# A change to a kernel

A Trainium2 kernel in raw Bass. Each change is traced through the code before it is run; then its result is given, and at the end why.

## The inputs

From the reference program:

~~~python
kernel_name = 'mk_gnn_resnorm_d1_gnn_r8_15c3ff'
~~~

The reference program's inputs, by name, type and shape:

~~~text
x: float32 [1250, 768]
src: int32 [41250]
dst: int32 [41250]
edge_weight1: float32 [41250, 1]
L0_gnn_W_ah: float32 [768, 768]
L0_gnn_b_ah: float32 [768]
L0_gnn_W0: float32 [768, 768]
L0_gnn_a_src0: float32 [4, 192]
L0_gnn_a_dst0: float32 [4, 192]
L0_gnn_b0: float32 [768]
L0_gnn_W1: float32 [768, 768]
L0_gnn_a_src1: float32 [4, 192]
L0_gnn_a_dst1: float32 [4, 192]
L0_gnn_b1: float32 [768]
L0_gnn_W2: float32 [768, 768]
L0_gnn_a_src2: float32 [4, 192]
L0_gnn_a_dst2: float32 [4, 192]
L0_gnn_b2: float32 [768]
L0_gnn_W_out: float32 [2304, 768]
L0_gnn_b_out: float32 [768]
~~~

## The kernel

This version passes the check below. Parts that the changes do not touch are left out, as marked.

~~~python
from contextlib import ExitStack
import concourse.bass as bass
from concourse import mybir
N, D = 1250, 768
LAYERS, HEADS = 3, 4
C = D // HEADS
EDGES = 41250
SLOPE = 0.2
EPS = 1e-05
PT = 125
NT = N // PT
KP = 128
KT = D // KP
LH = LAYERS * HEADS
WD = 12
NW = -(-N // WD)
NP = NW * WD
# ... lines 18 to 28 left out
GE = 33
# ... lines 30 to 32 left out
BATCHES = [(0, 4, 4), (4, 8, 12), (12, 20, 24), (24, 32, 40), (40, 52, 60), (60, 76, 84), (84, 96, NW)]
WIDEST = max(z - a for a, m, z in BATCHES)
ONES = 3
# ... lines 36 to 41 stand in the diff
GROUPS = [(g, min(4, NT - g)) for g in range(0, NT, 4)]
X1_ORDER = [(m, 0) for m in range(KT)] + [(m, g) for m in range(KT) for g in (1, 2)]
X1_STEPS = KT * len(X1_ORDER)
HALF = D // 2
LAST = ((0, BANK), (BANK, D))
HW = C + 1
# ... lines 48 to 66 stand in the diff
XSLOTS = 2
VSLOTS = 3
NOBODY = -3.0e38
ROWS16 = (slice(0, 112), slice(112, PT))
# ... lines 71 to 85 left out
def gnn_program(nc, x, xT_rows, dst, edges, W_ah, b_ah, W_all, a_all, b_all, W_out, b_out, out):
    f32, f32r, f16, bf16 = mybir.dt.float32, mybir.dt.float32r, mybir.dt.float16, mybir.dt.bfloat16
# ... lines 88 to 91 left out
    as_dram = nc.dram_tensor("as_dram", (LH, N), f32).ap()
    u_dram = nc.dram_tensor("u_dram", (2 * LH, N), f32).ap()
    xs_dram = nc.dram_tensor("xs_dram", (NT, KP, OK, PT), f32).ap()
    with ExitStack() as ctx:
        def sb(name, shape, dt=f32):
# ... lines 97 to 103 left out
        R_CNT = region("R_CNT", 6304)
        R_W = region("R_W", 11440)
        R_X1 = region("R_X1", 7504)
        R_XIN = region("R_XIN", 7616)
        R_MASK = region("R_MASK", 6256)
        R_HOUT = region("R_HOUT", 2 * D)
        R_ROWS = region("R_ROWS", OK * D - 6256 - 2 * D)
        R_EXP = region("R_EXP", 5000)
        assert at["R_W"] == at["R_CNT"] + 4 * 6304
        assert at["R_ROWS"] == at["R_MASK"] + 4 * (6256 + 2 * D)
        def rounded(name, region, start, shape):
            return nc.alloc_sbuf_tensor_at(name, [128, *shape], f32r, offset=at[region] + 4 * start)
        def view(region, start, rows, shape, dt=f32):
            size = 1
            for s in shape:
                size *= s
            words = size * (2 if dt in (f16, bf16, u16) else 4) // 4
            v = region[0:rows, start:start + words]
            if dt != f32:
                v = v.bitcast(dt)
            names = "abcd"[:len(shape)]
            if len(shape) > 1:
                v = v.rearrange(f"p ({' '.join(names)}) -> p {' '.join(names)}",
                                **dict(zip(names[1:], shape[1:])))
            return v, start + words
        cntT, _ = view(R_CNT, 0, PT, (NT, NP), u16)
        mask, _ = view(R_MASK, 0, PT, (NT, N), bf16)
# ... lines 131 to 145 left out
        x1T, _ = view(R_X1, 0, KP, (KT, N))
        x1_lo = rounded("x1_lo", "R_X1", 0, (KT, N))
# ... lines 148 to 168 left out
        win_at, o = view(R_EXP, o, KP, (NW,))
        Wa, o = view(R_EXP, o, KP, (2, C), bf16)
        key_e, o = view(R_EXP, o, KP, (2 * CPW * WIDEST,))
        key_room = (key_e, key_j, key_t)
        e8_more, o = view(R_EXP, o, KP, (1, MORE_CPW, 2), i32)
        keys_more, o = view(R_EXP, o, KP, (1, 2 * MORE_CPW), f16)
# ... lines 175 to 193 stand in the diff
        expo, _ = view(R_EXP, o, PT, (XSLOTS, N))
        uB1, o = view(R_X1, 0, KP, (2, N))
        uB = [uB0, uB1]
        masked2, o = view(R_X1, o, PT, (TAKEN, N), bf16)
        uT2, o = view(R_X1, o, 2 * LH, (N,))
        z2, o = view(R_X1, o, PT, (2, NT, LH))
        amax_late, _ = view(R_X1, o, PT, (NT,))
        att, o = view(R_XIN, 0, PT, (NT, 2 * C))
        xsT, _ = view(R_XIN, o, KP, (PK, N))
# ... lines 203 to 205 left out
        xs_first, _ = view(R_EXP, 0, KP, (OK, PT))
# ... lines 207 to 210 left out
        xres, _ = view(R_W, 9832, PT, (2, D))
        yt, o = view(R_EXP, 2504, PT, (2, D))
        boB, _ = view(R_EXP, o, PT, (D,))
        yo, _ = view(R_XIN, 4512, PT, (2, D))
        h_outs, _ = view(R_HOUT, 0, 128, (2, D))
        h_out = h_outs[0:PT]
        ident = sb("ident", [128, 128])
        ident16 = sb("ident16", [128, 128], f16)
# ... lines 219 to 225 stand in the diff
        b_ah_sb = sb("b_ah_sb", [KP, KT])
        b_all_sb = sb("b_all_sb", [KP, OK])
# ... lines 228 to 238 left out
        ps = ctx.enter_context(nc.psum_tensor("ps", [128, 8 * BANK], f32))
        bank = lambda b: ps[:, b * BANK:(b + 1) * BANK]
# ... lines 241 to 243 left out
        names = """edges_in small_in consts_made edges_f reach_sb reachT_ps ab_sb rows_ps table_sb
            turn_ps turn_sb ones_ready win_done acc_free stage_sb mask_mm mask_ready
# ... lines 246 to 252 stand in the diff
        x0_in = [sem(f"x0_in{i}") for i in range(G0_PARTS)]
        x_in = [sem(f"x_in{g}") for g in range(len(GROUPS))]
# ... lines 255 to 257 left out
        asB_in = [sem("asB_in0"), sem("asB_in1")]
# ... lines 259 to 263 left out
        a_in = [sem(f"a_in{l}") for l in range(LAYERS)]
# ... lines 265 to 273 left out
        def w_half(n):
            return W_all[n // 2].rearrange("(k p) f -> p k f", p=KP)[:, :, n % 2 * HALF:(n % 2 + 1) * HALF]
# ... lines 276 to 278 left out
        def load_slots(eng, kind, w0, w1, signal):
            for a in range(w0, w1, 4):
                z = min(a + 4, w1)
                _, places = nc.values_load_multi_w_load_instructions(
# ... lines 283 to 288 left out
        def _(sp):
# ... lines 290 to 292 left out
            def load_a(l):
                if l >= 2:
                    sp.wait_ge(S["v_made"], 2 * HEADS * KT * (l - 1))
                sp.dma_start(aB[l % 2].rearrange("p w f -> p (w f)"),
                             a_all[l:l + 1].rearrange("l w f -> l (w f)").broadcast_to((KP, 2 * D))).then_inc(a_in[l], 16)
            def load_v(l, k):
                i = KT * l + k
                if i >= VSLOTS:
                    sp.wait_ge(S["v_made"], 2 * HEADS * (i - VSLOTS + 1))
                sp.dma_start(Wv[:, i % VSLOTS], W_all[l, k * KP:(k + 1) * KP]).then_inc(wv_in[i % VSLOTS], 16)
            sp.wait_ge(x0_in[G0_PARTS - 2], 16)
            load_a(0)
            for k in range(V_HEAD):
                load_v(0, k)
            sp.wait_ge(S["table_sb"], 1)
# ... lines 308 to 314 stand in the diff
                    if (l, k) == (1, VSLOTS):
# ... lines 316 to 322 stand in the diff
            with sp.Fori(0, more) as t:
                with sp.Fori(0, each) as w:
                    sp.wait_ge(S["more_read"], t * NW + w + 1)
                    start = sp.value_load(table[0:1, ds(w, 1)], min_val=0, max_val=EDGES)
# ... lines 327 to 342 stand in the diff
            sp.wait_ge(S["u_stored"], 16)
            uu = u_dram.rearrange("(w h) n -> h w n", w=2)
            def load_u(p, q):
                sp.dma_start(uB[q], uu[ds(2 * p + q, 1)].broadcast_to((KP, 2, N))).then_inc(uB_in[q], 16)
# ... lines 347 to 352 left out
            sp.wait_ge(h_stored[0], 32 * (NT // 2 + 1))
            sp.wait_ge(h_stored[1], 32 * (NT // 2 + 1))
            sp.wait_ge(S["hB_ones"], 1)
            for q in range(2):
                load_h(0, q)
            sp.wait_ge(S["h_ps"], NT * PARTS)
            load_u(0, 1)
            sp.wait_ge(h_stored[0], 32 * (LAYERS * NT // 2 + 1))
            sp.wait_ge(h_stored[1], 32 * (LAYERS * NT // 2 + 1))
            def load_pair(p):
                for q in range(2):
                    sp.wait_ge(S["u_used"], 2 * p + q - 1)
                    load_u(p, q)
                    sp.wait_ge(S["p_used"], PSLOTS + NT * (2 * p + q - 1))
# ... lines 367 to 369 left out
            def store_u(nth, h0, h1):
                sp.wait_ge(S["uT_sb"], (nth + 1) * len(GROUPS))
# ... lines 372 to 374 left out
                sp.wait_ge(S["u_stored"], 16 * (1 + 2 * nth))
# ... lines 376 to 379 left out
            sp.wait_ge(S["xs_stored"], 16 * PK * (PAIRS - 1))
            sp.wait_ge(S["u_used"], LH - 1)
            sp.dma_start(xs_first[:, 0:early], xs_dram[0, :, 0:early]).then_inc(S["first_in"], 16)
            sp.wait_ge(S["u_used"], LH)
# ... lines 384 to 413 left out
        def _(pool):
            n = [0]
            def link(ins):
                n[0] += 1
                ins.then_inc(S["pchain"], 1)
                pool.wait_ge(S["pchain"], n[0])
# ... lines 420 to 434 left out
            nc.gpsimd.tensor_copy(ident16[:], ident[:]).then_inc(S["consts_made"], 1)
            pool.wait_ge(S["table_sb"], 1)
            for i, (w0, mid, w1) in enumerate(BATCHES):
                load_slots(pool, mybir.EngineType.Pool, mid, w1, win_in_pool[i])
            for second in range(2):
                for b in range(NT):
                    in_b = [w for w in range(NW) if in_block(w * WD + second * (WD - 1)) == b]
# ... lines 442 to 451 stand in the diff
                for k in range(PK):
                    pool.wait_ge(S["attT_sb"], 9 * p + 3 * k + 4)
# ... lines 454 to 456 left out
                pool.sem_inc(S["xs_free"], 1)
            pool.sem_inc(S["xs_free"], 1)
            with pool.Fori(0, PAIRS - 2) as p:
                store_pair(p)
            pool.wait_ge(S["max_made"], LH * NT)
# ... lines 462 to 466 left out
        def _(act):
# ... lines 468 to 517 left out
            for un in range(NU):
# ... lines 519 to 522 left out
                for b in range(NT - 1):
                    if block_after(b) == un:
                        act.wait_ge(S["mask_mm"], b + 1)
                        mask_out(mask[:, b:b + 1], 2, S["mask_ready"])
            x1_out(x1_upto(NU - 1) // KT)
# ... lines 528 to 542 stand in the diff
                act.wait_ge(S["consts_made"], 5)
                more, each = passes(act)
                with act.Fori(0, more) as t:
                    with act.Fori(0, each) as w:
                        nth = t * NW + w
                        for second in range(2):
                            act.wait_ge(S["more_mm"], 2 * nth + second + 2)
                            mask_out(mask[:, ds(block_of(act, w, second), 1)], 4, S["more_mask"])
                            act.wait_ge(S["more_mask"], 4 * nth + 2 * second + 3)
                act.sem_inc(S["mask_ready"], 1)
            act.sem_inc(h_stored[0], 32)
            act.sem_inc(h_stored[1], 32)
            def shifts_out(first, place):
# ... lines 556 to 561 stand in the diff
                    i, slot = 5 * c + t // 2, (5 * c + t // 2) % 2
# ... lines 563 to 570 stand in the diff
                        act.wait_ge(S["h_sb"], NT * n + t + 5)
                        for rows in ROWS16:
                            act.dma_start(h_dram.rearrange("(t p) (m h) c -> p t m (h c)", p=PT, h=2)
# ... lines 574 to 592 stand in the diff
                n = 2 * NT * p + r
                act.wait_ge(S["x_ready"], n + 1)
                act.wait_ge(S["p_used"], n + 1)
                act.wait_ge(S["scores_ready"], 1)
                nc.scalar.activation(prob[r % PSLOTS], expo[:, r % XSLOTS], ACT.Exp,
                                     bias=s02[:, r % NT, ds(2 * p + r // NT, 1)]).then_inc(S["exp_done"], 1)
            act.sem_inc(S["out_evac"], NT + 1)
            act.sem_inc(S["attT_sb"], 1)
            for n in range(PARTS):
                h_part(n)
            def head_out(p, q):
# ... lines 604 to 606 left out
                for t in range(NT):
                    o = out_at(q, t)
                    nc.scalar.activation(att[:, t, q * C:(q + 1) * C], ps[0:PT, o:o + C], ACT.Copy,
                                         scale=rinv[:, q, t:t + 1]).then_inc(S["out_evac"], 1)
            def features(p, k):
                if k == 0:
                    act.wait_ge(S["xs_free"], p + 1)
                    nc.scalar.copy(b_pair[:], b_all_sb[:, ds(PK * p, PK)]).then_inc(S["b_pair_sb"], 1)
                    act.wait_ge(S["b_pair_sb"], p + 1)
                for i, (g, w) in enumerate(GROUPS):
                    act.wait_ge(S["attT_ps"], 9 * p + 3 * k + i + 2)
                    nc.scalar.activation(xsT[:, k, g * PT:(g + w) * PT], bank(5 + i)[:, 0:w * PT], ACT.Relu,
                                         bias=b_pair[:, k:k + 1]).then_inc(S["attT_sb"], 1)
            def pair(p, last, nth=None):
                for r in range(NT, 2 * NT if last else 3 * NT):
                    exp_tile(p, r)
                    if nth is not None and r == NT:
                        act.wait_ge(S["u_stored"], 16 * (2 * nth - 1))
                        shifts_out(nth * len(GROUPS), uT2)
                    if r == NT + EARLY + XSLOTS:
                        head_out(p, 0)
                    if r == 2 * NT + EARLY + XSLOTS:
                        head_out(p, 1)
                    if not last and r >= 3 * NT - PK:
                        features(p, r - (3 * NT - PK))
                if last:
                    act.wait_ge(S["p_ready"], LH * NT)
                    act.wait_ge(S["wo_in"], 16)
                    for k in range(HI_FIRST):
                        round_wo(k)
                    head_out(p, 1)
                    for k in range(PK):
                        features(p, k)
            def round_wo(k):
# ... lines 641 to 648 stand in the diff
            act.wait_ge(xs_in[1], 16)
            act.wait_ge(S["p_used"], PSLOTS + LH * NT)
            nc.scalar.copy(xs_hi[1][:, 0:early], xs_raw[1][:, 0:early]).then_inc(S["xs_hi"], 1)
            act.wait_ge(S["attT_sb"], 9 * PAIRS + 1)
            nc.scalar.copy(xs_hi[1][:, early:OK], xsT[:, :, PT:2 * PT]).then_inc(S["late_hi"], 1)
            for k in range(HI_FIRST, OK):
                round_wo(k)
            for t in range(NT):
                if 2 <= t + 1 < NT:
# ... lines 658 to 661 left out
                    nc.scalar.copy(xs_hi[(t + 1) % 2][:], xs_raw[(t + 1) % 2]).then_inc(S["xs_hi"], 1)
# ... lines 663 to 665 left out
        def _(dve):
            n = [0]
            def link(ins):
                n[0] += 1
                ins.then_inc(S["chain"], 1)
                dve.wait_ge(S["chain"], n[0])
# ... lines 672 to 679 left out
            groups = e_f.rearrange("p (g e) -> p g e", e=GE)
# ... lines 681 to 699 left out
            def reduce_v(l, k):
                i = KT * l + k
                if k == 0:
                    dve.wait_ge(a_in[l], 16)
                dve.wait_ge(wv_in[i % VSLOTS], 16 * (i // VSLOTS + 1))
                for w in range(2):
                    for h in range(HEADS):
                        m = 2 * HEADS * i + HEADS * w + h
                        col = w * LH + l * HEADS + h
                        if m >= 2:
                            dve.wait_ge(S["v_made"], m - 1)
                        nc.vector.tensor_tensor_reduce(out=Wa[:, m % 2], in0=Wv[:, i % VSLOTS, h * C:(h + 1) * C],
                                                       in1=aB[l % 2][:, w, h * C:(h + 1) * C], scale=1.0, scalar=0.0,
                                                       op0=ALU.mult, op1=ALU.add, accum_out=V[:, k, col:col + 1]
                                                       ).then_inc(S["v_made"], 1)
# ... lines 715 to 740 left out
            for i, (w0, mid, w1) in enumerate(BATCHES):
# ... lines 742 to 751 left out
                if i == 0:
# ... lines 753 to 760 left out
                    dve.sem_inc(S["table_sb"], 1)
            def more_counts():
# ... lines 763 to 766 left out
                with dve.Fori(0, more) as t:
                    with dve.Fori(0, each) as w:
                        nth = t * NW + w
                        done = [0]
                        def step(ins):
                            done[0] += 1
                            ins.then_inc(S["more_chain"], 1)
                            dve.wait_ge(S["more_chain"], nth * MORE_STEPS + done[0])
                        dve.wait_ge(S["more_in"], nth * 16 + 16)
                        key_columns(e8_more, keys_more, win_at[:, ds(w, 1)], 1, MORE_CPW, key_room_more, step)
                        dve.sem_inc(S["more_read"], 1)
                        one_hots(keys_more[:, 0], ones_more, MORE_CPW).then_inc(S["more_ones"], 1)
                        dve.wait_ge(S["more_ps"], nth + 1)
# ... lines 780 to 782 left out
                        for second in range(2):
                            dve.wait_ge(S["more_mm"], 2 * nth + second + 1)
                            nc.vector.tensor_scalar(stage_more, cntT[:, :, ds(block_of(dve, w, second) * PT, PT)], 0.0, None,
                                                    ALU.is_equal).then_inc(S["more_stage"], 1)
            def rest_x1(g, m0, m1):
                o, w = GROUPS[g][0] * PT, GROUPS[g][1] * PT
# ... lines 789 to 809 stand in the diff
                dve.wait_ge(S["max_made"], NT * h1)
                link(nc.vector.tensor_tensor(z0, amax[:, :, h0:h1], ad, ALU.add))
                link(nc.vector.tensor_scalar(z1, z0, SLOPE, None, ALU.mult))
                link(nc.vector.tensor_tensor(z0, z0, z1, ALU.max))
                link(nc.vector.tensor_scalar(z1, ad, SLOPE, None, ALU.mult))
# ... lines 815 to 834 stand in the diff
                q = r // NT
                if r % NT == 0:
                    dve.wait_ge(uB_in[q], 16 * p + 16)
                dve.wait_ge(S["exp_done"], n + 1)
                nc.vector.scalar_tensor_tensor(out=expo[:, r % XSLOTS], in0=uB[q][0:PT, 0],
                                               scalar=s08[:, r % NT, ds(2 * p + q, 1)], in1=uB[q][0:PT, 1],
                                               op0=ALU.add, op1=ALU.max).then_inc(S["x_ready"], 1)
                if r % NT == NT - 1:
                    dve.wait_ge(S["x_ready"], n + 1)
                    dve.sem_inc(S["u_used"], 1)
            def weight_tile(p, r):
                p, r = p + r // (2 * NT), r % (2 * NT)
                dve.wait_ge(S["exp_done"], 2 * NT * p + r + XSLOTS + 1)
                nc.vector.scalar_tensor_tensor(out=prob[r % PSLOTS], in0=prob[r % PSLOTS], scalar=HUGE,
                                               in1=cntT[:, r % NT, 0:N], op0=ALU.min, op1=ALU.mult
                                               ).then_inc(S["p_ready"], 1)
            def invert(p, q):
                dve.wait_ge(S["p_used"], 2 * NT * p + NT * (q + 1) + PSLOTS)
                dve.wait_ge(S["out_evac"], NT * (2 * p + q + 1) + 1)
                for t0, t1 in ((0, 4), (4, NT)):
                    o = out_at(q, t0)
                    ins = nc.vector.tensor_scalar(rsum[:, q, t0:t1], ps[0:PT, o:o + (t1 - t0) * 256]
                                                  .rearrange("p (t w) -> p t w", w=256)[:, :, C], 1e-16, None, ALU.add)
# ... lines 858 to 863 stand in the diff
                dve.wait_ge(S["max_made"], NT * (DEFER + pp) + e * TAKEN)
            def late_max(pp, e, j):
                b = e * TAKEN + j
                nc.vector.tensor_tensor_reduce(out=masked2[:, j], in0=mask[:, b], in1=asB[0:PT, pp], scale=1.0,
                                               scalar=NOBODY, op0=ALU.add, op1=ALU.max,
                                               accum_out=amax_late[:, b:b + 1]).then_inc(S["max_made"], 1)
            def late_move(pp):
                dve.wait_ge(S["max_made"], NT * (DEFER + pp) + NT)
                nc.vector.tensor_copy(amax[:, :, ds(DEFER + pp, 1)].rearrange("p t o -> p (t o)"), amax_late
                                      ).then_inc(S["late_moved"], 1)
            def pair(p, last, late=None):
                for r in range(EARLY + 1, (2 * NT if last else 2 * NT + EARLY + 1)):
                    if late is not None and r == EARLY + 1:
                        late_ready(*late)
                    if not (last and r + XSLOTS >= 2 * NT):
                        exponent_tile(p, r + XSLOTS)
                    weight_tile(p, r)
# ... lines 881 to 887 stand in the diff
                        invert(p, 0)
# ... lines 889 to 899 stand in the diff
                for e in range(2):
                    pair(2 * pp + e, False, late=(pp, e))
            dve.wait_ge(S["late_moved"], 3)
            dve.wait_ge(S["uT_ps"], 2 * len(GROUPS))
            shifts(DEFER, LH, z2)
# ... lines 905 to 918 left out
            nc.vector.tensor_tensor(xs_lo[1][:, 0:early], xs_raw[1][:, 0:early], xs_hi[1][:, 0:early].bitcast(f32),
                                    ALU.subtract).then_inc(S["xs_lo"], 1)
            dve.wait_ge(S["late_hi"], 1)
            nc.vector.tensor_tensor(xs_lo[1][:, early:OK], xsT[:, :, PT:2 * PT], xs_hi[1][:, early:OK].bitcast(f32),
                                    ALU.subtract).then_inc(S["late_lo"], 1)
# ... lines 924 to 959 left out
        def _(pe):
            mm = nc.tensor.matmul
# ... lines 962 to 1015 left out
            mm(bank(3)[0:1, NW:2 * NW], ab[:, 2:3], ident[0:NW, 0:NW], start=True, stop=True).then_inc(S["rows_ps"], 1)
            for s in range(KT // G0_PARTS, X1_HEAD):
                x1_step(s)
            for un in range(NU):
# ... lines 1020 to 1022 left out
                for b in range(NT - 1):
                    if block_after(b) == un:
                        pe.wait_ge(S["stage_sb"], bank_of(b) + 1)
                        pe.wait_ge(S["mask_ready"], 2 * b)
# ... lines 1027 to 1031 left out
            pe.wait_ge(S["mask_ready"], 2 * (NT - 1))
            mask_block(stage[:, :, (NT - 1) % 2 * PT:((NT - 1) % 2 + 1) * PT], 2, S["mask_mm"])
            for s in range(half_way, X1_STEPS):
                x1_step(s)
            pe.wait_ge(S["mask_ready"], 2 * NT)
# ... lines 1037 to 1043 stand in the diff
                    for i in range(3):
                        ins = h_product(n, t, k, i, k == blocks[-1] and i == 2)
                return ins
            def hi_terms(t):
                for i in range(2):
                    if i == 1:
                        pe.wait_ge(S["w_lo"], 1)
                        pe.wait_ge(S["v_lo"], 1)
# ... lines 1052 to 1067 stand in the diff
                more, each = passes(pe)
                pe.wait_ge(S["h_sb"], 3)
                with pe.Fori(0, more) as t:
                    with pe.Fori(0, each) as w:
                        nth = t * NW + w
                        h_products(0, 1, range(KT // 2))
                        pe.wait_ge(S["more_ones"], nth + 1)
                        edge_products(bank(7)[0:PT, 256:256 + MC], ones_more, MORE_CPW, True, True).then_inc(S["more_ps"], 1)
                        h_products(0, 1, range(KT // 2, KT - 1))
                        pe.wait_ge(S["more_stage"], 2 * nth + 1)
                        pe.wait_ge(S["more_mask"], 4 * nth + 1)
                        mask_block(stage_more, 4, S["more_mm"])
                        h_products(0, 2, range(KT - 2))
                        pe.wait_ge(S["more_stage"], 2 * nth + 2)
                        pe.wait_ge(S["more_mask"], 4 * nth + 3)
                        mask_block(stage_more, 4, S["more_mm"])
            pe.sem_inc(S["h_sb"], 4)
            pe.sem_inc(S["p_used"], PSLOTS)
# ... lines 1086 to 1088 left out
            def h_part(n):
                pe.wait_ge(S["w_hi"], n + 1)
                if n == 0:
                    pe.wait_ge(S["v_hi"], 1)
                    hi_terms(0)
                    hi_terms(3)
                    lo_terms(0).then_inc(S["h_ps"], 1)
# ... lines 1096 to 1101 stand in the diff
                    if n == 0 and t < 3:
                        ins = h_products(n, t, range(KT - t, KT))
                    elif n == 0:
# ... lines 1105 to 1115 stand in the diff
                pe.wait_ge(S["amax_done"], count)
                for i, (g, w) in enumerate(GROUPS):
                    for tt in range(w):
                        ins = nc.tensor.transpose(bank(5 + i)[0:2 * LH, tt * PT:(tt + 1) * PT], u[:, g + tt],
                                                  ident[0:PT, 0:PT])
                    ins.then_inc(S["uT_ps"], 1)
            for n in range(PARTS):
                h_part(n)
            pe.wait_ge(S["uT_sb"], len(GROUPS))
            pe.wait_ge(S["h_sb"], 4 + PARTS * NT)
            pe.sem_inc(S["attT_ps"], 1)
# ... lines 1127 to 1132 left out
            def tile(p, r):
# ... lines 1134 to 1137 left out
                pe.wait_ge(S["p_ready"], 2 * NT * p + r + 1)
                if j == 0:
                    pe.wait_ge(S["out_evac"], NT * (2 * p + q) + 1)
                    if q == 1:
                        pe.wait_ge(S["attT_sb"], 9 * p + 1)
                if j < 2:
                    columns(p, q, j, range(4, NT))
                if j == 1:
# ... lines 1146 to 1148 left out
                    ins.then_inc(S["p_used"], 1)
                if j >= 1:
                    columns(p, q, j, OWN_FIRST if j > 1 else range(4)).then_inc(S["p_used"], 1)
            def features(p, k):
                if k == 0:
                    pe.wait_ge(S["out_evac"], NT * (2 * p + 3) + 1)
                for i, (g, w) in enumerate(GROUPS):
                    if k > 0:
                        pe.wait_ge(S["attT_sb"], 9 * p + 3 * (k - 1) + i + 2)
                    else:
                        pe.wait_ge(S["attT_sb"], 9 * p + 1)
                    for t in range(w):
                        ins = nc.tensor.transpose(bank(5 + i)[:, t * PT:(t + 1) * PT],
                                                  att[:, g + t, k * KP:(k + 1) * KP], ident[0:PT, 0:PT])
                    ins.then_inc(S["attT_ps"], 1)
            def pair(p, last, nth=None):
                for r in range(FEAT, 2 * NT if last else 2 * NT + FEAT):
# ... lines 1166 to 1179 stand in the diff
            pair(PAIRS - 2, False, nth=2)
            pair(PAIRS - 1, True)
            pe.wait_ge(S["wo_in"], 16)
            pe.wait_ge(S["first_in"], 16)
            pe.wait_ge(S["out_evac"], NT * LH + 1)
            for k in range(OK):
# ... lines 1186 to 1188 left out
                if k == early:
                    pe.wait_ge(S["attT_sb"], 9 * PAIRS + 1)
# ... lines 1191 to 1196 left out
            pe.sem_inc(S["y_ps"], 1)
# ... lines 1198 to 1256 left out
~~~

## The check

Each version is built for the chip and then run in the instruction-level simulator with its race detector on. The run must end, and the outputs must be finite and agree with the reference within bounds. A version can fail by a data race, a semaphore race, a deadlock, NaN or inf, wrong values, a read of memory that it has not written, or a refusal by the build. The simulator fills memory that was never written with NaN and refuses most reads of bytes that still belong to an earlier tile.

## Change 1, to the kernel above

~~~diff
--- before.py
+++ after.py
@@ -36,6 +36,8 @@
 RING = 250
 X1_HEAD = 12
 V_HEAD = 1
+V_TURN = 2
+V_AHEAD = V_TURN + 2
 G0_PARTS = 3
 BANK = 512
 COLS = [(c, min(BANK, N - c)) for c in range(0, N, BANK)]
@@ -48,19 +50,23 @@
 PAIRS = LH // 2
 DEFER = LH - 2
 ROUND_A = 8
-ROUND_B_AT = 5
-HS = HALF + 2 * LH
+ROUND_B_AT = 3
+SCORED = [2 * ROUND_A, 2 * HEADS]
+REST_W_AT = {(0, NT - 1): 2, (3, 0): 3, (5, 0): 4, (7, 1): 5}
+EXP_IN = 6
 TAKEN = 2 * NT // (PAIRS - 2)
 LATE_AT = (5, 14, 16, 18, 20)
 PARTS = 2 * LAYERS
 W0_AT = 15
-ROUND_AT = 4
+V_LAST_AT = 7
+ROUND_AT = 5
+RAW_AT = 1
 HI_FIRST = 3
 HEAD_START = 3
 FEAT = 6
 EARLY = 2
-U_AT = 2
-EXP_AT = NT - 3
+U_AT = 4
+EXP_AT = NT - 2
 PK = 2 * C // KP
 OK = LAYERS * KT
 PSLOTS = 5
@@ -175,19 +181,19 @@
         key_more, o = view(R_EXP, o, KP, (4 * MORE_CPW,))
         key_room_more = (key_more[:, 0:2 * MORE_CPW], key_more[:, 2 * MORE_CPW:3 * MORE_CPW], key_more[:, 3 * MORE_CPW:])
         ones_more, _ = view(R_W, 0, KP, (2 * MORE_CPW * PT,), f16)
-        asT, _ = view(R_ROWS, 2 * N, LH, (N,))
-        w_at = [(0, 7504)] + [(4808, 2504), (0, 7504)] * 2 + [(4808, 2504)]
-        Wl_hi = [rounded("Wl_hi0", "R_EXP", 0, (KT, HS))]
-        Wl_hi += [rounded(f"Wl_hi{n}", "R_W", w_at[n][0], (KT, HALF)) for n in range(1, PARTS)]
-        Wl_lo = [rounded("Wl_lo0", "R_W", w_at[0][1], (KT, HS))]
-        Wl_lo += [rounded(f"Wl_lo{n}", "R_W", w_at[n][1], (KT, HALF)) for n in range(1, PARTS)]
-        w_raw = [view(R_W, w_at[0][1], KP, (KT, HS))[0][:, :, 0:HALF]]
-        w_raw += [view(R_W, w_at[n][1], KP, (KT, HALF))[0] for n in range(1, PARTS)]
+        asT, _ = view(R_ROWS, 2 * N, ROUND_A, (N,))
+        w_at = [(0, 7504), (4864, 2504), (0, 7504), (4808, 2504), (0, 7504), (4808, 2504)]
+        w_wide = [HALF + v for v in SCORED] + [HALF] * (PARTS - 2)
+        Wl_hi = [rounded("Wl_hi0", "R_EXP", 0, (KT, w_wide[0]))]
+        Wl_hi += [rounded(f"Wl_hi{n}", "R_W", w_at[n][0], (KT, w_wide[n])) for n in range(1, PARTS)]
+        Wl_lo = [rounded(f"Wl_lo{n}", "R_W", w_at[n][1], (KT, w_wide[n])) for n in range(PARTS)]
+        w_raw = [view(R_W, w_at[n][1], KP, (KT, w_wide[n]))[0][:, :, 0:HALF] for n in range(PARTS)]
         asB, o = view(R_ROWS, 0, KP, (2, N))
         masked, o = view(R_ROWS, o, PT, (2, N), bf16)
         z, o = view(R_ROWS, o, PT, (2, NT, LH))
         stage_more, _ = view(R_ROWS, o, PT, (NT, PT), f16)
         uT, _ = view(R_ROWS, o, 2 * LH, (N,))
+        asT_last, _ = view(R_ROWS, o, HEADS, (N,))
         prob = [view(R_W, N * i, PT, (N,))[0] for i in range(PSLOTS)]
         hB, _ = view(R_W, 7576, PT, (2, NT, HW))
         uB0, o = view(R_EXP, 0, KP, (2, N))
@@ -219,7 +225,12 @@
         u_place = sb("u_place", [128, NT * 2 * LH])
         u = u_place[0:PT].rearrange("p (t h) -> p t h", t=NT)
         V = u_place[:, 0:KT * 2 * LH].rearrange("p (k h) -> p k h", k=KT)
+        heads_of = [slice(0, ROUND_A), slice(ROUND_A, LH)]
+        V_part = [V.rearrange("p k (w h) -> p k w h", w=2)[:, :, :, h] for h in heads_of]
         asad = sb("asad", [PT, NT, 2 * LH])
+        asad_part = [asad[:].rearrange("p t (w h) -> p t w h", w=2)[:, :, :, h] for h in heads_of]
+        def score_columns(n, w):
+            return w[n][:, :, HALF:w_wide[n]].rearrange("p k (w h) -> p k w h", w=2)
         s08 = sb("s08", [PT, NT, LH])
         s02 = sb("s02", [PT, NT, LH])
         amax = sb("amax", [PT, NT, LH])
@@ -246,7 +257,7 @@
             more_in more_chain more_read more_ones more_ps more_stage more_mm more_mask
             v_made v_hi v_lo x1_lo asad_sb asT_ps asT_sb as_stored
             max_made scores_ready b_pair_sb uT_ps uT_sb u_stored
-            late_moved w_in w_hi w_lo h_ps h_sb x_ready exp_done p_ready p_used hB_ones
+            late_moved w_in_first w_in w_hi w_lo h_ps h_sb x_ready exp_done p_ready p_used hB_ones
             rsum_sb rinv_sb out_evac attT_ps attT_sb xs_stored xs_free u_used wo_in
             first_in late_hi late_lo bo_in wo_hi wo_used wo_lo xs_hi xs_lo res_used y_ps y_sum stat_done std_done yo_ready chain pchain amax_done""".split()
         S = {n: sem(n) for n in names}
@@ -308,7 +319,7 @@
             for i, (w0, mid, w1) in enumerate(BATCHES):
                 load_slots(sp, mybir.EngineType.SP, w0, mid, win_in[i])
             for l in range(LAYERS):
-                for k in range(V_HEAD if l == 0 else 0, KT):
+                for k in range(V_HEAD if l == 0 else 0, V_AHEAD if l == 2 else KT):
                     load_v(l, k)
                     if (l, k) == (0, VSLOTS):
                         load_a(1)
@@ -316,7 +327,7 @@
                         load_a(2)
                     if (l, k) == (2, 0):
                         sp.wait_ge(S["turn_ps"], x1_whole(3))
-                        sp.dma_start(w_raw[0], w_half(0)).then_inc(S["w_in"], 16)
+                        sp.dma_start(w_raw[0], w_half(0)).then_inc(S["w_in_first"], 16)
             sp.wait_ge(S["turn_ps"], x1_whole(KT - 1))
             sp.dma_start(w_raw[1], w_half(1)).then_inc(S["w_in"], 16)
             more, each = passes(sp)
@@ -327,16 +338,23 @@
                     sp.dma_start(e8_more[:, 0].rearrange("p i s -> p (i s)"),
                                  edges[ds(start + t * MORE + SLOT, MORE)].rearrange("(p i) s -> p (i s)", i=MORE_CPW)
                                  ).then_inc(S["more_in"], 16)
+            for k in range(V_AHEAD, KT):
+                load_v(2, k)
             def load_as(hh):
                 if hh >= 2:
                     sp.wait_ge(S["max_made"], NT * (hh - 1))
                 sp.dma_start(asB[:, hh % 2], as_dram[hh:hh + 1].broadcast_to((KP, N))).then_inc(asB_in[hh % 2], 16)
+            last = GROUPS[-1][0] * PT
+            sp.wait_ge(S["asT_sb"], len(GROUPS) - 1)
+            sp.dma_start(as_dram[0:ROUND_A, 0:last], asT[:, 0:last]).then_inc(S["as_stored"], 16)
             sp.wait_ge(S["asT_sb"], len(GROUPS))
-            sp.dma_start(as_dram, asT).then_inc(S["as_stored"], 16)
-            sp.wait_ge(S["as_stored"], 16)
-            load_as(0)
-            load_as(1)
-            for hh in range(2, LH):
+            sp.dma_start(as_dram[0:ROUND_A, last:N], asT[:, last:N]).then_inc(S["as_stored"], 16)
+            sp.wait_ge(S["as_stored"], 32)
+            for hh in range(LH):
+                if hh == ROUND_A:
+                    sp.wait_ge(S["asT_sb"], 2 * len(GROUPS))
+                    sp.dma_start(as_dram[ROUND_A:LH], asT_last).then_inc(S["as_stored"], 16)
+                    sp.wait_ge(S["as_stored"], 48)
                 load_as(hh)
             sp.wait_ge(S["uT_sb"], len(GROUPS))
             sp.dma_start(u_dram, uT).then_inc(S["u_stored"], 16)
@@ -442,10 +460,6 @@
                     ins = nc.gpsimd.iota(block_no[0:1, second * NW + in_b[0]:second * NW + in_b[-1] + 1],
                                          pattern=[[0, len(in_b)]], base=b, channel_multiplier=0)
             ins.then_inc(S["consts_made"], 1)
-            for n in range(PARTS):
-                pool.wait_ge(S["w_hi"], n + 1)
-                nc.gpsimd.tensor_tensor(Wl_lo[n][:, :, 0:HALF], w_raw[n], Wl_hi[n][:, :, 0:HALF].bitcast(f32), ALU.subtract
-                                        ).then_inc(S["w_lo"], 1)
             pool.wait_ge(S["h_ps"], NT * (PARTS - 1))
             nc.gpsimd.memset(hB[:, :, :, C:HW], 1.0).then_inc(S["hB_ones"], 1)
             def store_pair(p):
@@ -528,15 +542,17 @@
             act.wait_ge(S["mask_mm"], NT)
             mask_out(mask[:, NT - 1:NT], 2, S["mask_ready"])
             def round_w(n):
-                act.wait_ge(S["w_in"], 16 * n + 16)
+                act.wait_ge(S["w_in"] if n else S["w_in_first"], 16 * max(n, 1))
                 nc.scalar.copy(Wl_hi[n][:, :, 0:HALF], w_raw[n]).then_inc(S["w_hi"], 1)
+            def round_v(n):
+                act.wait_ge(S["v_made"], 2 * HEADS * KT * (2 + n))
+                nc.scalar.copy(score_columns(n, Wl_hi), V_part[n]).then_inc(S["v_hi"], 1)
             for i in range(x1_upto(NU - 1) // KT + 1, len(X1_ORDER)):
                 x1_out(i)
                 if i == W0_AT:
                     act.wait_ge(S["win_done"], NU)
                     round_w(0)
-            act.wait_ge(S["v_made"], 2 * HEADS * KT * LAYERS)
-            nc.scalar.copy(Wl_hi[0][:, :, HALF:HS], V).then_inc(S["v_hi"], 1)
+                    round_v(0)
             act.sem_inc(S["exp_done"], XSLOTS)
             def more_masks():
                 act.sem_inc(S["more_mask"], 1)
@@ -556,6 +572,11 @@
                 for i, (g, w) in enumerate(GROUPS):
                     act.wait_ge(S["uT_ps"], first + i + 1)
                     nc.scalar.copy(place[:, g * PT:(g + w) * PT], bank(5 + i)[0:2 * LH, 0:w * PT]).then_inc(S["uT_sb"], 1)
+            def source_rows(out, first, groups):
+                for i, (g, w) in enumerate(groups):
+                    act.wait_ge(S["asT_ps"], first + i + 1)
+                    nc.scalar.copy(out[:, g * PT:(g + w) * PT], bank(5 + GROUPS.index((g, w)))[0:out.shape[0], 0:w * PT]
+                                   ).then_inc(S["asT_sb"], 1)
             def h_part(n):
                 l, c = n // 2, n % 2
                 for t in range(NT):
@@ -563,8 +584,9 @@
                     act.wait_ge(S["h_ps"], NT * n + t + 1)
                     if t % 2 == 0:
                         act.wait_ge(h_stored[slot], 32 * (NT // 2 * l + i // 2 + 1))
-                    if n == 0:
-                        nc.scalar.copy(asad[:, t], bank(t % 4)[0:PT, HALF:HS]).then_inc(S["asad_sb"], 1)
+                    if n < 2:
+                        nc.scalar.copy(asad_part[n][:, t], bank((2 * c + t) % 4)[0:PT, HALF:w_wide[n]]
+                                       .rearrange("p (w h) -> p w h", w=2)).then_inc(S["asad_sb"], 1)
                     nc.scalar.copy(h_out[:, slot, t % 2 * HALF:(t % 2 + 1) * HALF],
                                    bank((2 * c + t) % 4)[0:PT, 0:HALF]).then_inc(S["h_sb"], 1)
                     if t % 2:
@@ -574,19 +596,24 @@
                                           [rows, t - 1:t + 1, n:n + 1],
                                           h_out[rows, slot].rearrange("p (t o f) -> p t o f", t=2, o=1)
                                           ).then_inc(h_stored[slot], 16)
-                    if t == NT - 1 and n + 2 < PARTS:
-                        act.dma_start(w_raw[n + 2], w_half(n + 2)).then_inc(S["w_in"], 16)
+                    if t == RAW_AT and 1 <= n < PARTS - 1:
+                        act.dma_start(w_raw[n + 1], w_half(n + 1)).then_inc(S["w_in"], 16)
                     if t == ROUND_AT and n < PARTS - 1:
                         round_w(n + 1)
-                    if n == 1 and t == 0:
-                        for i, (g, w) in enumerate(GROUPS):
-                            act.wait_ge(S["asT_ps"], i + 1)
-                            nc.scalar.copy(asT[:, g * PT:(g + w) * PT], bank(5 + i)[0:LH, 0:w * PT]).then_inc(S["asT_sb"], 1)
+                    if n == 0 and t == V_LAST_AT:
+                        round_v(1)
+                    if n == 0 and t == NT - 2:
+                        source_rows(asT, 0, GROUPS[:-1])
+                    if n == 0 and t == NT - 1:
+                        source_rows(asT, len(GROUPS) - 1, GROUPS[-1:])
+                    if n == 2 and t == 0:
+                        source_rows(asT_last, len(GROUPS), GROUPS)
                     if n == 0 and t == 0:
                         more_masks()
                     if n == PARTS - 1 and t - EXP_AT in (0, 1):
                         exp_tile(0, t - EXP_AT)
                     if t == U_AT and n == PARTS - 1:
+                        act.wait_ge(S["as_stored"], 48)
                         shifts_out(0, uT)
             def exp_tile(p, r):
                 p, r = p + r // (2 * NT), r % (2 * NT)
@@ -641,8 +668,9 @@
                 nc.scalar.copy(Wo_hi[:, k], Wo_sb[:, k]).then_inc(S["wo_hi"], 1)
             for r in range(2, NT):
                 exp_tile(0, r)
-            pair(0, False, nth=1)
-            with act.Fori(1, PAIRS - 2) as p:
+            pair(0, False)
+            pair(1, False, nth=1)
+            with act.Fori(2, PAIRS - 2) as p:
                 pair(p, False)
             pair(PAIRS - 2, False, nth=2)
             pair(PAIRS - 1, True)
@@ -789,21 +817,35 @@
                 dve.wait_ge(S["turn_sb"], m1 if g == 0 else KT + 2 * (m1 - 1) + g)
                 nc.vector.tensor_tensor(x1_lo[:, m0:m1, o:o + w], x1T[:, m0:m1, o:o + w],
                                         x1_hi[:, m0:m1, o:o + w].bitcast(f32), ALU.subtract).then_inc(S["x1_lo"], 1)
-            for l in range(LAYERS):
+            def rest_w(n):
+                dve.wait_ge(S["w_hi"], n + 1)
+                nc.vector.tensor_tensor(Wl_lo[n][:, :, 0:HALF], w_raw[n], Wl_hi[n][:, :, 0:HALF].bitcast(f32), ALU.subtract
+                                        ).then_inc(S["w_lo"], 1)
+            def rest_v(n):
+                dve.wait_ge(S["v_hi"], n + 1)
+                nc.vector.tensor_tensor(score_columns(n, Wl_lo), V_part[n], score_columns(n, Wl_hi).bitcast(f32), ALU.subtract
+                                        ).then_inc(S["v_lo"], 1)
+            for l in range(2):
                 for k in range(V_HEAD if l == 0 else 0, KT):
                     reduce_v(l, k)
-            rest_x1(0, 0, 1)
-            dve.wait_ge(S["v_hi"], 1)
-            nc.vector.tensor_tensor(Wl_lo[0][:, :, HALF:HS], V, Wl_hi[0][:, :, HALF:HS].bitcast(f32), ALU.subtract
-                                    ).then_inc(S["v_lo"], 1)
-            rest_x1(0, 1, KT)
+            rest_x1(0, 0, KT)
+            for k in range(V_TURN - 1):
+                reduce_v(2, k)
+            rest_w(0)
+            rest_v(0)
+            reduce_v(2, V_TURN - 1)
             more_counts()
             rest_x1(1, 0, KT)
             rest_x1(2, 0, KT)
-            dve.wait_ge(S["asad_sb"], NT)
-            nc.vector.tensor_scalar(s08[:], asad[:, :, 0:LH], 1.0 - SLOPE, None, ALU.mult)
-            link(nc.vector.tensor_scalar(s02[:], asad[:, :, 0:LH], SLOPE, None, ALU.mult))
-            dve.sem_inc(S["scores_ready"], 1)
+            for k in range(V_TURN, KT):
+                reduce_v(2, k)
+            rest_w(1)
+            rest_v(1)
+            def slopes():
+                dve.wait_ge(S["asad_sb"], 2 * NT)
+                nc.vector.tensor_scalar(s08[:], asad[:, :, 0:LH], 1.0 - SLOPE, None, ALU.mult)
+                link(nc.vector.tensor_scalar(s02[:], asad[:, :, 0:LH], SLOPE, None, ALU.mult))
+                dve.sem_inc(S["scores_ready"], 1)
             def shifts(h0, h1, z):
                 ad = asad[:, :, LH + h0:LH + h1]
                 z0, z1 = z[:, 0, :, 0:h1 - h0], z[:, 1, :, 0:h1 - h0]
@@ -815,20 +857,6 @@
                 link(nc.vector.tensor_tensor(u[:, :, h0:h1], ad, z0, ALU.subtract))
                 link(nc.vector.tensor_tensor(u[:, :, LH + h0:LH + h1], z1, z0, ALU.subtract))
                 dve.sem_inc(S["amax_done"], 1)
-            dve.wait_ge(S["mask_ready"], 2 * NT + 1)
-            for hh in range(DEFER):
-                dve.wait_ge(asB_in[hh % 2], 16 * (hh // 2 + 1))
-                for b in range(NT):
-                    i = NT * hh + b
-                    if i >= 2:
-                        dve.wait_ge(S["max_made"], i - 1)
-                    nc.vector.tensor_tensor_reduce(out=masked[:, i % 2], in0=mask[:, b], in1=asB[0:PT, hh % 2], scale=1.0,
-                                                   scalar=NOBODY, op0=ALU.add, op1=ALU.max,
-                                                   accum_out=amax[:, b, hh:hh + 1]).then_inc(S["max_made"], 1)
-                if hh == ROUND_A - 1:
-                    for w in range(2):
-                        link(nc.vector.memset(u[:, :, w * LH + ROUND_A:(w + 1) * LH], 0.0))
-                    shifts(0, ROUND_A, z)
             def exponent_tile(p, r):
                 p, r = p + r // (2 * NT), r % (2 * NT)
                 n = 2 * NT * p + r
@@ -858,6 +886,28 @@
                 ins.then_inc(S["rsum_sb"], 1)
                 dve.wait_ge(S["rsum_sb"], 2 * p + q + 1)
                 nc.vector.reciprocal(rinv[:, q], rsum[:, q]).then_inc(S["rinv_sb"], 1)
+            dve.wait_ge(S["mask_ready"], 2 * NT + 1)
+            for hh in range(DEFER):
+                dve.wait_ge(asB_in[hh % 2], 16 * (hh // 2 + 1))
+                for b in range(NT):
+                    i = NT * hh + b
+                    if (hh, b) in REST_W_AT:
+                        rest_w(REST_W_AT[hh, b])
+                    if (hh, b) == (4, 0):
+                        slopes()
+                    if hh == DEFER - 1 and EXP_IN <= b < EXP_IN + XSLOTS:
+                        exponent_tile(0, b - EXP_IN)
+                    if hh == DEFER - 1 and b >= EXP_IN + XSLOTS:
+                        weight_tile(0, b - EXP_IN - XSLOTS)
+                    if i >= 2:
+                        dve.wait_ge(S["max_made"], i - 1)
+                    nc.vector.tensor_tensor_reduce(out=masked[:, i % 2], in0=mask[:, b], in1=asB[0:PT, hh % 2], scale=1.0,
+                                                   scalar=NOBODY, op0=ALU.add, op1=ALU.max,
+                                                   accum_out=amax[:, b, hh:hh + 1]).then_inc(S["max_made"], 1)
+                if hh == ROUND_A - 1:
+                    for w in range(2):
+                        link(nc.vector.memset(u[:, :, w * LH + ROUND_A:(w + 1) * LH], 0.0))
+                    shifts(0, ROUND_A, z)
             def late_ready(pp, e):
                 dve.wait_ge(asB_in[pp], 16 * ((DEFER + pp) // 2 + 1))
                 dve.wait_ge(S["late_moved"], pp + 1)
@@ -881,7 +931,7 @@
                     for j in range(TAKEN):
                         if late is not None and LATE_AT[j] == r:
                             late_max(*late, j)
-                    if late == (0, 0) and r == ROUND_B_AT:
+                    if late == (0, 1) and r == ROUND_B_AT:
                         dve.wait_ge(S["uT_ps"], len(GROUPS))
                         shifts(ROUND_A, DEFER, z)
                     if r == NT + EARLY:
@@ -889,11 +939,10 @@
                 invert(p, 1)
                 if late is not None and late[1] == 1:
                     late_move(late[0])
-            for r in range(XSLOTS):
-                exponent_tile(0, r)
             for r in range(EARLY + 1):
                 exponent_tile(0, r + XSLOTS)
-                weight_tile(0, r)
+                if r >= NT - EXP_IN - XSLOTS:
+                    weight_tile(0, r)
             dve.wait_ge(S["h_ps"], NT * PARTS)
             dve.sem_inc(S["late_moved"], 1)
             for pp in range(LH - DEFER):
@@ -1037,7 +1086,7 @@
             TERMS = ((x1_hi, Wl_hi), (x1_hi, Wl_lo), (x1_lo, Wl_hi))
             def h_product(n, t, k, i, last):
                 xx, ww = TERMS[i]
-                return mm(bank((2 * (n % 2) + t) % 4)[0:PT, 0:HS if n == 0 else HALF], xx[:, k, t * PT:(t + 1) * PT], ww[n][:, k],
+                return mm(bank((2 * (n % 2) + t) % 4)[0:PT, 0:w_wide[n]], xx[:, k, t * PT:(t + 1) * PT], ww[n][:, k],
                           start=(k == 0 and i == 0), stop=last, skip_group_check=True)
             def h_products(n, t, blocks):
                 for k in blocks:
@@ -1052,16 +1101,16 @@
                     for k in range(KT):
                         h_product(0, t, k, i, False)
             def lo_terms(t):
-                pe.wait_ge(S["x1_lo"], 2 + (t >= 4) + (t >= 8))
+                pe.wait_ge(S["x1_lo"], 1 + (t >= 4) + (t >= 8))
                 for k in range(KT):
                     ins = h_product(0, t, k, 2, k == KT - 1)
                 return ins
-            def scores_turn():
-                pe.wait_ge(S["asad_sb"], NT)
-                for i, (g, w) in enumerate(GROUPS):
+            def source_turn(n, heads, groups):
+                for g, w in groups:
+                    pe.wait_ge(S["asad_sb"], NT * n + g + w)
                     for tt in range(w):
-                        ins = nc.tensor.transpose(bank(5 + i)[0:LH, tt * PT:(tt + 1) * PT], asad[:, g + tt, 0:LH],
-                                                  ident[0:PT, 0:PT])
+                        ins = nc.tensor.transpose(bank(5 + GROUPS.index((g, w)))[0:heads.stop - heads.start, tt * PT:(tt + 1) * PT],
+                                                  asad[:, g + tt, heads], ident[0:PT, 0:PT])
                     ins.then_inc(S["asT_ps"], 1)
             def more_counts():
                 pe.sem_inc(S["more_mm"], 1)
@@ -1096,6 +1145,8 @@
                     more_counts()
                 else:
                     pe.wait_ge(S["w_lo"], n + 1)
+                if n == 1:
+                    pe.wait_ge(S["v_lo"], 2)
                 for t in range(1 if n == 0 else 0, NT):
                     if n > 0 or t > 3:
                         pe.wait_ge(S["h_sb"], NT * n + t + 1)
@@ -1105,11 +1156,17 @@
                         if t > 3:
                             hi_terms(t)
                         ins = lo_terms(t)
+                    elif n == 1 and t == 0:
+                        h_products(n, t, range(KT // 2))
+                        source_turn(0, heads_of[0], GROUPS[-1:])
+                        ins = h_products(n, t, range(KT // 2, KT))
                     else:
                         ins = h_products(n, t, range(KT))
                     ins.then_inc(S["h_ps"], 1)
-                    if n == 1 and t == 0:
-                        scores_turn()
+                    if n == 0 and t == NT - 2:
+                        source_turn(0, heads_of[0], GROUPS[:-1])
+                    if n == 2 and t == 0:
+                        source_turn(1, heads_of[1], GROUPS)
                     if t == U_AT and n == PARTS - 1:
                         shifts(1)
             def shifts(count):
@@ -1166,14 +1223,15 @@
                     if nth is not None and r == NT:
                         pe.wait_ge(S["uT_sb"], (nth + 1) * len(GROUPS))
                     tile(p, r)
-                    if nth == 1 and r == NT - 2:
-                        shifts(2)
                     if r >= 2 * NT + FEAT - PK:
                         features(p, r - (2 * NT + FEAT - PK))
             for r in range(FEAT):
                 tile(0, r)
-            pair(0, False, nth=1)
-            with pe.Fori(1, PAIRS - 2) as p:
+            pair(0, False)
+            pe.wait_ge(S["attT_sb"], 9 + 1)
+            shifts(2)
+            pair(1, False, nth=1)
+            with pe.Fori(2, PAIRS - 2) as p:
                 pair(p, False)
             pe.wait_ge(S["attT_sb"], 9 * (PAIRS - 2) + 1)
             shifts(3)
~~~

### Trace

1. Hunks in order.
 - Constants: `V_TURN`=2, `V_AHEAD`=4, `SCORED`=[16, 8], `EXP_IN`=6; `ROUND_AT` 5, `RAW_AT` 1, `U_AT` 4, `EXP_AT` 8.
 - Layout: `asT` shrinks to 8 rows; `asT_last` is new in R_ROWS; `w_at` and `w_wide` move `Wl_hi`/`Wl_lo`.
 - New views `V_part` and `asad_part`; new semaphore `w_in_first`.
 - SP: late `load_v(2, 4..5)`; `as_dram` stored in three pieces; `load_as` in one loop.
 - Pool: the `w_lo` subtraction is removed.
 - ACT: `round_v`, `source_rows`, raw weight loads at t=1, and `nth=1` moved to pair 1.
 - DVE: `rest_w`, `rest_v`, `slopes`; the maxima loop moves below `invert` and gains weight rests, exponent tiles and weight tiles.
 - PE: split score turns in banks 5 to 7, and `shifts(2)` moved.

2. Constants by hand: N=1250, NT=10, KT=6, LH=12, HALF=384, DEFER=10, ROUND_A=8, XSLOTS=2. GROUPS is (0,4), (4,4), (8,2).

3. Do the new weight places overlap? Widths are 400, 392, 384, giving 2400, 2352 and 2304 words. `Wl_lo0` is 7504..9904, `Wl_lo1` 2504..4856, `Wl_hi1` 4864..7216, `Wl_hi2` 0..2304, `Wl_lo2` 7504..9808, `Wl_hi3` 4808..7112, `Wl_lo3` 2504..4808. `w_raw[2]` overwrites `Wl_lo0` at n=1, t=1, after `h_ps` has reached 12, so every part 0 product (10) has completed. `w_raw[3]`, at n=2, t=1, follows `h_ps` 22, so part 1 is done with `Wl_lo1`. Both overwrites are ordered.

4. Can `w_in` be met by the wrong load? `w_raw[0]` has its own semaphore. `round_w(1)` waits for 16, and only SP's `w_raw[1]` can give it, because ACT issues `w_raw[2]` later, at n=1, t=1. Each further load is issued after the previous wait, so one is in flight at a time.

5. Do the V reductions and loads progress? `load_v(2, 3)` has i=15 and waits for `v_made` 8·13=104, which DVE reaches after `reduce_v(2, 0)`, the one call made before `rest_w(0)`. SP has already sent `w_raw[0]` after `load_v(2, 0)`. `round_v(0)` waits for 96, which is layers 0 and 1, exactly heads 0 to 7. The later blocks 4 and 5 are loaded after SP's passes, and `reduce_v(2, 2..5)` runs after DVE's passes. `round_v(1)` waits for 144. No cycle stands here. The places of `Wv` and `aB` are in left-out lines, so whether `Wl_hi1` or `stage_more` touches them cannot be settled.

6. Is `x1_lo` still counted correctly? `rest_x1` now makes three increments, and `lo_terms` waits for `1 + (t >= 4) + (t >= 8)`. The counts agree.

7. Score turns. At n=0, t=8 PE waits for `asad_sb` 4 and then 8, and ACT reads banks 5 and 6 after `asT_ps` 1 and 2. At n=1, t=0 PE waits for `asad_sb` 10 and writes bank 7; ACT, at the end of n=0, waits for `asT_ps` 3. PE reaches that turn once `w_lo` and `v_lo` are 2. Those need `round_w(1)` at t=5 and `round_v(1)` at t=7, both ahead of ACT's wait. The turn for heads 8 to 11 waits for `asad_sb` 20, 10·1+g+w at its largest. This closes without a cycle.

8. `as_dram`. The first eight rows need `asT_sb` 2 and then 3, and `as_stored` 32 precedes the first load. Rows 8 to 11 need `asT_sb` 6 and `as_stored` 48 before `load_as(8)`. `asT` lies under `masked` (2500..3750), but DVE writes there only after `asB_in`, hence after the store. `asT_last` shares bytes with `uT`, and `act.wait_ge(S["as_stored"], 48)` precedes `shifts_out(0, uT)`.

9. The removed Pool block: DVE now subtracts in place from `w_raw[n]` after `w_hi` reaches n+1. The operands are SBUF, legal for VectorE. Rest 2 comes at (hh, b)=(0, 9), 3 at (3, 0), 4 at (5, 0) and 5 at (7, 1). PE needs `w_lo` n+1 for part n, and nothing in those maxima waits for a PE part later than the ones producing scores.

10. The maxima loop gains `if hh == DEFER - 1 and EXP_IN <= b < EXP_IN + XSLOTS: exponent_tile(0, b - EXP_IN)`. At hh=9, b=6 this calls `exponent_tile(0, 0)` before the reduction with i=96. Its first wait, since r % NT is 0, is `dve.wait_ge(uB_in[q], 16 * p + 16)`, that is `uB_in[0]` at 16. By then DVE has issued reductions 0 to 95, so `max_made` can reach at most 96.

11. Who increments `uB_in[0]`? `load_u` does, an SP transfer whose definition and calls stand after `sp.wait_ge(S["u_stored"], 16)`. That wait follows the store of `u_dram`, which follows the whole loop `for hh in range(LH)` and `sp.wait_ge(S["uT_sb"], len(GROUPS))`.

12. What does that loop need at its end? `load_as(10)` waits for `max_made` 10·9=90, which is met after head 8. `load_as(11)` waits for `max_made` 10·10=100, because `asB[:, 1]` still serves head 9. SP runs its stream in order, so it stands there until 100.

13. Could `max_made` hold an offset, or another increment? `shifts(0, 8)` waits for 80 as its exact count, the loop itself waits for `i - 1`, and `late_ready` waits for `NT * (DEFER + pp) + e * TAKEN`. All fit a count from zero. The only other printed increment is `late_max`, later on DVE's own stream. So 97 to 100 come only from reductions 96 to 99, which stand behind DVE's wait.

14. The cycle is therefore: DVE before i=96 waits for `uB_in[0]`; SP waits for `max_made` 100 before it can store `u_dram` and load `uB0`; the missing four increments are DVE's. The old order put `exponent_tile(0, 0)` after head 9's last reduction, so SP's 100 was reached first. ACT's initial `exp_done` of 2 meets the other wait of the tile but does not help here.

15. Remaining places, briefly. `weight_tile(0, 0..1)` at b=8, 9 and the trailing loop with `r >= 2` cover weight tiles 0 to 2 once each. PE's `shifts(2)` and `shifts_out` at pair 1 match `ROUND_B_AT` in late (0, 1). They are beyond the stop.

16. Weighing: the waits in steps 10 to 14 fail on every schedule, with no timing in play. The only competing doubt is the unseen place of `Wv`, which is merely possible. The forecast is that DVE and SP wait on each other for ever in head 9 of the maxima.

Verdict before the run: it deadlocks (chance of passing: 4 in 100).

### Result

The version deadlocked.

~~~text
DeadlockException: Deadlock detected!
simulate(): machine quiescent with 5 timeline(s) still parked — deadlock:
  Core 0: DVE waits for SP, SP waits for DVE.
  The program has branches, so an instruction said to be still to come may never run.
  Core 0: DVE is stuck at I-3724 (EventSemaphore, just before kernel.py:867): uB_in0 (Sem208) is 0 and must be >= 16. SP I-680 (DMACopy, kernel.py:364) would add 16, but comes 2 instructions after I-676, where SP is stuck; 3 more instructions would add to it.
  Core 0: SP is stuck at I-676 (DMACopy, kernel.py:346): max_made (Sem133) is 96 and must be >= 100. DVE I-9756 (ISA, kernel.py:904) would add 1, but comes 3 instructions after I-3724, where DVE is stuck; 23 more instructions would add to it.
  Core 0: PL is stuck at I-9447 (FusedRegOps, just before kernel.py:468): attT_sb (Sem155) is 1 and must be >= 4. ACT I-2021 (Activation, kernel.py:645) would add 1, but comes 82 instructions after I-1879, where ACT is stuck; 44 more instructions would add to it.
  Core 0: ACT is stuck at I-1879 (EventSemaphore, just before kernel.py:624): x_ready (Sem146) is 0 and must be >= 1. DVE I-3725 (TensorScalarPtr, kernel.py:867) would add 1, but comes 1 instruction after I-3724, where DVE is stuck; 119 more instructions would add to it.
  Core 0: PE is stuck at I-6773 (EventSemaphore, just before kernel.py:1187): h_sb (Sem145) is 63 and must be >= 64. ACT I-1882 (TensorCopy, kernel.py:590) would add 1, but comes 2 instructions after I-1879, where ACT is stuck.
~~~

## Trying a fix

Steps 10 to 14 found it: DVE's uB_in0, 0 of 16, is the new exponent_tile wait, and SP's max_made, 96 of 100, is load_as(11). The shift store and uB0 load must precede that wait; uB0 is needed in head 9, row 11 only later.

~~~diff
--- before.py
+++ after.py
@@ -351,5 +351,5 @@
             sp.dma_start(as_dram[0:ROUND_A, last:N], asT[:, last:N]).then_inc(S["as_stored"], 16)
             sp.wait_ge(S["as_stored"], 32)
-            for hh in range(LH):
+            for hh in range(LH - 1):
                 if hh == ROUND_A:
                     sp.wait_ge(S["asT_sb"], 2 * len(GROUPS))
@@ -369,4 +369,5 @@
                                  ).then_inc(hB_in[q], 16)
             load_u(0, 0)
+            load_as(LH - 1)
             sp.wait_ge(h_stored[0], 32 * (NT // 2 + 1))
             sp.wait_ge(h_stored[1], 32 * (NT // 2 + 1))
~~~

SP now needs only max_made 90 and uT_sb 3 before storing u_dram and, likely in the left-out lines, loading uB0; ACT had already passed shifts_out when it stuck. DVE then reaches 100 and frees load_as(11). Counts and places stay unchanged. The remaining risk is a fault hidden later: the moved second shifts and the left-out place of store_u. A pass is more likely than not. Chance of passing: 76 in 100.

The patched version gave wrong values.

~~~text
output 0 (1250, 768): relative error 3.414e-02 (under 2e-2 is asked for); farthest at (419, 469): -2.442507743835449 for -2.050194501876831
~~~

### A second try, on top of the first

The run shows the first fault gone: the program ends, and another one that the deadlock hid now shows. Output 0 is off by 3.414e-02 where under 2e-2 is asked, at (419, 469), with no race named. With V_TURN = 2 only blocks 0 and 1 of layer 2 are reduced before DVE's more_counts(); blocks 2 and 3 are already loaded, and aB[0] is held. DVE then writes ones_more and stage_more, the latter at words 3990 to 4615 of R_ROWS, and reduces blocks 2 to 5 afterwards. The places of Wv and aB are left out; likely one lies under those writes, spoiling V for heads 8 to 11. Before the change every reduction came first. The repair must finish all operands before that scratch is written: V_TURN = KT, with V_AHEAD capped at KT.

~~~diff
--- before.py
+++ after.py
@@ -37,6 +37,6 @@
 X1_HEAD = 12
 V_HEAD = 1
-V_TURN = 2
-V_AHEAD = V_TURN + 2
+V_TURN = KT
+V_AHEAD = min(V_TURN + 2, KT)
 G0_PARTS = 3
 BANK = 512
~~~

All six layer 2 blocks are now loaded before SP's passes and reduced before more_counts(). load_v(2, 5), i=17, needs v_made 120, reached before rest_w(0), so no cycle is added; round_v(1) still counts 144. Split parts, weight rests and early exponent tiles stay. The doubt is the diagnosis: it rests on unseen places, and the wrong values might come from elsewhere. That leaves a pass somewhat likelier than not. Chance of passing: 62 in 100.

The patched version passed the check.

The last run confirms that the cycle is gone and that reducing all of layer 2 first restores the values; the patched version was not run on a chip. Where `Wv` and `aB` lie was a guess at left-out lines. That DVE "then writes" the two scratch tiles holds only if the loops of `more_counts()` run at least one pass, and the number of passes is not printed. "Must" is false: other scratch places could do. It adds more order than needed, giving up the split at `V_TURN`. SP also does not need "only" two counts: `sp.wait_ge(S["as_stored"], 48)` precedes the store.

## Why change 1 failed

A wait cannot be met by increments that stand behind it in a cycle; this follows from the code and the message. Before the change the same order on SP was harmless, because the first exponent tile came after the whole maxima loop. A chip would hang too (not run): the Trainium skill's "Debugging Trainium Hangs" names unsatisfiable waits as a cause.

The second run showed another fault. Its rule is that an operand's bytes must stay untouched until its last read. A semaphore that orders a scratch write after the operand's load orders the accesses and does not keep the data, so a race detector can stay silent while values go wrong. Before the change all layer 2 blocks were reduced before `more_counts()`, so no write there could reach an operand that was still to be read. That changing `V_TURN` and `V_AHEAD` restored the values points to an operand of the late reductions being overwritten in between; that `stage_more` or `ones_more` does so is only possible. The places of `Wv` and `aB` are left out, the number of passes is not printed, and `rest_x1(1, 0, KT)` and `rest_x1(2, 0, KT)` stood in between as well.

The trace in hindsight. The forecast was right, by the right cause. Steps 10 to 14 decided it. The call that loads `uB0` is in left-out lines of the kernel, so step 11 rested on an unseen line. I-680 after I-676 bears it out, and the first try's diff prints the call, `load_u(0, 0)`.

Step 9 is false: "nothing in those maxima waits for a PE part later than the ones producing scores". Scores come from parts 0 and 1, but `rest_w(5)` at (7, 1) needs `w_hi` 6, given at n = 4, t = 5, after `h_ps` 46, so part 4. It is harmless: part 4's `w_lo` 5 comes from `rest_w(4)` at (5, 0), earlier on DVE. The run, in which ACT stopped in part 5, bears this out.

Step 5 left open whether `stage_more` touches `Wv` or `aB`, and step 16 called the place of `Wv` "merely possible" as a doubt. The wrong values after the first try, cured when the reductions moved ahead of `more_counts()`, make it likely that something in between overwrites an operand of the late reductions, though the places of `Wv` and `aB` are not printed.

To carry over. When work is moved earlier on one engine, past increments that another queue's in-order stream needs, list each new wait and walk the producer's stream backwards to see whether an earlier wait there needs a count that the moved code now holds back. When work is moved later, past writes to scratch, check that none of its operands shares bytes with that scratch.
